# A change to a kernel

A Trainium2 kernel in raw Bass. Each change is traced through the code before it is run; then its result is given, and at the end why.

## The inputs

From the reference program:

~~~python
kernel_name = 'mk_gnn_preln_d1_gnn_r8_3e21d9'
~~~

The reference program's inputs, by name, type and shape:

~~~text
x: float32 [12500, 256]
src: int32 [212500]
dst: int32 [212500]
edge_attr_64: float32 [212500, 64]
edge_weight: float32 [212500]
L0_gnn_w1: float32 [64, 256]
L0_gnn_b1: float32 [256]
L0_gnn_w2: float32 [256, 256]
L0_gnn_b2: float32 [256]
L0_gnn_ln_w: float32 [256]
L0_gnn_ln_b: float32 [256]
L0_gnn_wq: float32 [256, 256]
L0_gnn_bq: float32 [256]
L0_gnn_wk: float32 [256, 256]
L0_gnn_bk: float32 [256]
L0_gnn_wv: float32 [256, 256]
L0_gnn_bv: float32 [256]
L0_gnn_wo: float32 [256, 256]
L0_gnn_bo: float32 [256]
L0_gnn_gate: float32 [1]
~~~

## The kernel

This version passes the check below. Parts that the changes do not touch are left out, as marked.

~~~python
from contextlib import ExitStack
import concourse.bass as bass
from concourse import mybir
F32 = mybir.dt.float32
BF16 = mybir.dt.bfloat16
I16 = mybir.dt.int16
I32 = mybir.dt.int32
ALU = mybir.AluOpType
ACT = mybir.ActivationFunctionType
AX_X = mybir.AxisListType.X
P = 128
N = 12500
E = 212500
H = 256
# ... lines 15 to 40 left out
NB = 9
# ... lines 42 to 47 left out
DEPTH = 8
UNITS = -(-((E + BUCKETS * (UNIT - 1)) // UNIT) // DEPTH) * DEPTH
# ... lines 50 to 53 left out
TAB = 3 * H
# ... lines 55 to 58 left out
LAG = 3
QLAG = 1
# ... lines 61 to 63 left out
QC = 7
QCHUNKS = BUCKETS // QC
QAHEAD = 4
def build(nc, x, src, dst, rbf, weight, w1, b1, w2, b2, ln_w, ln_b, wq, bq, wk, bk, wv, bv, wo, bo, gate, out):
# ... lines 68 to 71 left out
    with ExitStack() as ctx:
        def sb(name, shape, dt, stack=ctx):
            return stack.enter_context(nc.sbuf_tensor(name, shape, dt))
# ... lines 75 to 79 left out
        unit_bucket = sb("unit_bucket", [1, UNITS + 2 * DEPTH], I32)
        prep(nc, sem, x, src, dst, rbf, weight, w1, b1, w2, b2, ln_w, ln_b, wq, bq, wk, bk, wv, bv, wo, bo,
             gate, recs, table, queries, base, ident, iota1, wos, unit_bucket)
        aggr = sb("aggr", [P, BUCKETS + QLAG, H], F32)
        edges(nc, sem, recs, table, queries, ident, iota1, unit_bucket, aggr)
        finish(nc, sem, base, out, ident, wos, aggr)
def prep(nc, sem, x, src, dst, rbf, weight, w1, b1, w2, b2, ln_w, ln_b, wq, bq, wk, bk, wv, bv, wo, bo,
         gate, recs, table, queries, base, ident, iota1, wos, unit_bucket):
    with ExitStack() as st:
        def sb(name, shape, dt=F32):
            return st.enter_context(nc.sbuf_tensor(name, shape, dt))
        def ps(name, shape, dt=F32):
            return st.enter_context(nc.psum_tensor(name, shape, dt))
# ... lines 93 to 109 left out
        both = sb("both", [P, VBUCKETS // 2])
# ... lines 111 to 146 left out
        kvx = sb("kvx", [P, NB, TAB])
        qf = sb("qf", [P, NB, H])
        xnT = sb("xnT", [P, NB, 2, P])
        early = kvx[:].rearrange("p t f -> p (t f)")
# ... lines 151 to 165 left out
        rT_ps = ps("rT_ps", [P, 4 * P])
        hid_ps = [ps(f"hid_ps{h}", [P, 4 * P]) for h in range(2)]
        w_ps = [ps(f"w_ps{k}", [P, 2, H]) for k in range(2)]
        tq_ps = ps("tq_ps", [P, 4 * P])
        kv_ps = ps("kv_ps", [P, 4 * P])
        cs_ps = ps("cs_ps", [P, TMAX])
# ... lines 172 to 202 left out
        def _(sp):
# ... lines 204 to 221 left out
            def load(g, q, turned):
                if turned is not None:
                    sp.wait_ge(s["rbf_turned"], turned)
                of = rbf_v[:, g * GC:(g + 1) * GC, :] if isinstance(g, int) else rbf_v[:, bass.ds(g * GC, GC), :]
# ... lines 226 to 239 left out
        def _(pool):
# ... lines 241 to 266 left out
            for c in range(ZPIECES):
                pool.indirect_dma_start(pieces, bass.IndirectOffsetOnAxis(ap=last_piece[:, c:c + 1], axis=0),
# ... lines 269 to 274 left out
            def scatter(g, k):
# ... lines 276 to 280 left out
                for t in range(LASTC if tail else GC):
                    pool.indirect_dma_start(recs, bass.IndirectOffsetOnAxis(ap=slot_i[:, q, t:t + 1], axis=0),
                                            rows[:, q, t, :], None).then_inc(scattered[q], 16)
                if tail:
                    pool.indirect_dma_start(recs, bass.IndirectOffsetOnAxis(ap=slot_i[0:TAIL, q, LASTC:LASTC + 1], axis=0),
# ... lines 286 to 296 left out
        def _(dve):
# ... lines 298 to 306 left out
            dve.tensor_scalar(cut[:, 0:BUCKETS], ids[:, 0:BUCKETS], -1.0, 0.5, ALU.mult, ALU.add).then_inc(s["bucket_ready"], 1)
# ... lines 308 to 315 left out
            link(dve.tensor_scalar(worth, pair_i, float(PAIR - 1), 1.0, ALU.mult, ALU.add))
            def tally(m, q):
                dve.scalar_tensor_tensor(equal[:, q * CPAD:(q + 1) * CPAD], pair, ids[:, bass.ds(m, 1)], worth, ALU.is_equal, ALU.mult,
                                         accum_out=both[:, bass.ds(m, 1)]).then_inc(s["tallied"], 1)
# ... lines 320 to 336 left out
            dve.tensor_scalar(count[:, VBUCKETS:], count[:, VBUCKETS:], 0.5, None, ALU.mult).then_inc(s["tallied"], 1)
# ... lines 338 to 344 left out
            link(dve.scalar_tensor_tensor(run[:, 0:BUCKETS], units_f[:], float(UNIT), tq_ps[:, 0:BUCKETS], ALU.mult, ALU.add))
            link(dve.tensor_copy(fill_f[:], kv_ps[:, 0:BUCKETS]))
            dve.scalar_tensor_tensor(fill_f[:], units_f[:], float(UNIT), fill_f[:], ALU.mult, ALU.add).then_inc(s["filled_to"], 1)
            dve.wait_ge(s["ends_turned"], 1)
            link(dve.tensor_copy(end_col[:], cs_ps[0:BUCKETS, 0:1]))
            link(dve.tensor_scalar(last_unit[:], end_col[:], float(ZPIECES), -float(ZPIECES), ALU.mult, ALU.add))
            link(dve.tensor_scalar(last_unit[:], last_unit[:], 0.0, None, ALU.max))
            link(dve.tensor_scalar(full_pieces[:], cs_ps[0:BUCKETS, 3 * P:3 * P + 1], 1.0 / ZROWS, -1.0, ALU.mult, ALU.add))
            link(dve.scalar_tensor_tensor(full_pieces[:], last_unit[:], -1.0, full_pieces[:], ALU.mult, ALU.add))
            link(dve.tensor_scalar(piece_f[:], piece[0:BUCKETS, :], full_pieces[:, 0:1], float(UNITS * ZPIECES), ALU.is_le, ALU.mult))
# ... lines 355 to 357 left out
            def compare(b, m, chunk, nth):
# ... lines 359 to 362 left out
                dve.tensor_scalar(eq[:, m, 0:T], bucket[:, c0:c0 + T], ids[:, bass.ds(b, 1)], None, ALU.is_equal).then_inc(s["compared"], 1)
            def count_up(b, m, chunk, nth):
# ... lines 365 to 369 left out
                dve.tensor_tensor_scan(cs_ps[:, 0:T], eq[:, m, 0:T], eq[:, m, 0:T], run[:, bass.ds(b, 1)], ALU.add, ALU.max).then_inc(s["scanned"], 1)
            def settle(b, m, chunk, nth):
# ... lines 372 to 376 left out
                dve.tensor_copy(run[:, bass.ds(b, 1)], cs_ps[:, T - 1:T]).then_inc(s["settled"], 1)
# ... lines 378 to 383 left out
            def row_pick(n):
                if n > 1:
                    dve.wait_ge(s["row_summed"], n - 1)
                for c in range(RB // QB):
                    dve.wait_ge(s["row_ranked"], n * (RB // QB) + c + 1)
                    of = rank_ps[c][:, 0:QB * BUCKETS].rearrange("p (r b) -> p r b", r=QB)
                    dve.tensor_tensor(prod[:, n % 2, c * QB:(c + 1) * QB], eqT[:, n % 2, c * QB:(c + 1) * QB], of, ALU.mult).then_inc(s["row_prod"], 1)
# ... lines 391 to 400 left out
            dve.tensor_scalar(meta[:, :, 2], src_i, 1.0, 1.0, ALU.mult, ALU.add).then_inc(s["meta_ready"], 1)
            dve.wait_ge(s["edges_loaded"], 16 * 4)
            dve.tensor_scalar(meta[:, :, 1], dst_i, 1.0, 1.0, ALU.mult, ALU.add).then_inc(s["meta_ready"], 1)
# ... lines 404 to 414 left out
            for k, of in enumerate((kv_ps, tq_ps)):
                dve.tensor_scalar(unit_bucket[:, LAG + 1 + k * HU:LAG + 1 + (k + 1) * HU], of[0:1, 0:HU], float(BUCKETS - 1), None, ALU.min)
            dve.memset(unit_bucket[:, 0:LAG + 1], 0)
            dve.memset(unit_bucket[:, LAG + 1 + UNITS:], 0).then_inc(s["unit_ready"], 1)
# ... lines 419 to 432 left out
            def normaliser(i, lo, h):
# ... lines 434 to 436 left out
                dve.tensor_tensor(r2[:, h, 0:n], r0[:, h, 0:n], r0[:, h, 0:n], ALU.mult).then_inc(s["small"], 1)
                dve.wait_ge(s["small"], c + 1)
                dve.tensor_tensor(r2[:, h, 0:n], r2[:, h, 0:n], ve[:, h, 0:n], ALU.mult).then_inc(s["small"], 1)
                dve.wait_ge(s["small"], c + 2)
                dve.tensor_scalar(r2[:, h, 0:n], r2[:, h, 0:n], -0.5, 1.5, ALU.mult, ALU.add).then_inc(s["small"], 1)
                dve.wait_ge(s["small"], c + 3)
                dve.tensor_tensor(rs[:, h, 0:n], r0[:, h, 0:n], r2[:, h, 0:n], ALU.mult).then_inc(s["small"], 1)
                dve.wait_ge(s["small"], c + 4)
                dve.scalar_tensor_tensor(nb[:, h, 0:n], mv[:, h, 0:n, 0], -1.0, rs[:, h, 0:n], ALU.mult, ALU.mult).then_inc(s["small"], 1)
# ... lines 446 to 466 left out
            def finish_xn(i, lo, k):
                n = tiles_of(lo - 1)
                if k == 0:
                    dve.wait_ge(s["z_done"], i * NB if lo < BATCHES else BUCKETS)
                    dve.tensor_tensor(hg[:, 0:n], hg[:, 0:n], lnw_b[:].unsqueeze(1).to_broadcast([P, n, H]), ALU.mult).then_inc(s["lnw_done"], 1)
                if k == 2:
# ... lines 473 to 475 left out
                    dve.tensor_tensor(kvx[:, 0:n, 2 * H:3 * H], hg[:, 0:n], lnb_b[:].unsqueeze(1).to_broadcast([P, n, H]), ALU.add).then_inc(s["xn_done"], 1)
            def tables(i, lo, t):
                c = (i - 1) * NB + t
                dve.wait_ge(s["kv_done"], c + 1)
                dve.tensor_tensor(kvx[:, t, 0:2 * H], kv_ps[:, 0:2 * H], bkv_b[:], ALU.add).then_inc(s["kv_out"], 1)
# ... lines 481 to 524 left out
        def _(pe):
# ... lines 526 to 541 left out
            for n in range(P // RB):
                pe.wait_ge(s["row_eq"], n + 1)
                for c in range(RB // QB):
                    if n:
                        pe.wait_ge(s["row_prod"], (n - 1) * (RB // QB) + c + 1)
                    pe.matmul(rank_ps[c][:, 0:QB * BUCKETS], tri_inc[:], eqT[:, n % 2, c * QB:(c + 1) * QB].rearrange("p r b -> p (r b)"),
                              start=True, stop=False, skip_group_check=True)
                    for r in range(QB):
                        p = n * RB + c * QB + r
                        m = pe.matmul(rank_ps[c][:, r * BUCKETS:(r + 1) * BUCKETS], ident[:, p:p + 1].to_broadcast([P, P]), run[:, 0:BUCKETS],
                                      start=False, stop=(r == QB - 1), skip_group_check=True)
                    m.then_inc(s["row_ranked"], 1)
                for r in range(RB):
                    p = n * RB + r
                    m = pe.matmul(cs_ps[:, 2 * P:2 * P + BUCKETS], single[:, P - 1 - p:2 * P - 1 - p], eqT[:, n % 2, r], start=(p == 0), stop=(p == P - 1), skip_group_check=True)
# ... lines 557 to 560 left out
            def turn(g, k, i, final):
# ... lines 562 to 576 left out
            def filters(g, k, j):
# ... lines 578 to 581 left out
                for h in range(2):
                    for c in range(2):
                        m = pe.matmul(w_ps[j % 2][:, h, :], hid[:, k % 2, c, h, j * P:(j + 1) * P], w2s[:, c, :],
                                      start=(h == 0 and c == 0), stop=(c == 1), skip_group_check=True)
                m.then_inc(s["w_done"], 1)
            def node_turn(i, lo, t):
# ... lines 588 to 595 left out
                for k in range(2):
                    m = pe.transpose(tq_ps[:, k * P:(k + 1) * P], kvx[:, t, 2 * H + k * P:2 * H + (k + 1) * P], ident[:])
# ... lines 598 to 612 left out
            turn(0, 0, 0, False)
            turn(1, 1, 0, False)
# ... lines 615 to 617 left out
            def body(i, lo):
                end = lo == BODIES - 1
                for k in range(BODY):
# ... lines 621 to 629 left out
                    if more2:
                        turn(g + 2, k + 2, i, end and k + 2 == BODY - 1)
# ... lines 632 to 643 left out
        def _(act):
            def load_x(batch, lo):
                n = tiles_of(lo)
                if lo < BATCHES - 1:
                    rows_x = x[batch * NB * P:(batch + 1) * NB * P, :] if isinstance(batch, int) else x[bass.ds(batch * (NB * P), NB * P), :]
# ... lines 649 to 656 left out
            def tally(b, q, n):
                if n is not None:
                    act.wait_ge(s["counted"], n)
                act.activation(tallied[:, q * CPAD:(q + 1) * CPAD], bucket[:], ACT.Sign, bias=cut[:, bass.ds(b, 1)],
                               accum_out=above[:, bass.ds(b, 1)]).then_inc(s["counted"], 1)
# ... lines 662 to 668 left out
            act.activation(wkvs[:, :, H:2 * H], wkvs[:, :, H:2 * H], ACT.Copy, scale=gate_b[:, 0:1]).then_inc(s["gated"], 1)
            act.activation(bkv_b[:, H:2 * H], bkv_b[:, H:2 * H], ACT.Copy, scale=gate_b[:, 0:1]).then_inc(s["gated"], 1)
            act.wait_ge(s["meta_ready"], 4)
            def evacuate(g, k):
# ... lines 673 to 675 left out
                act.activation(rT[:, k % 2, :], rT_ps[:], ACT.Copy).then_inc(s["rT_out"], 1)
# ... lines 677 to 683 left out
            def place(g, k, i, lo):
# ... lines 685 to 687 left out
                act.activation(rows[:, q, :, H:REC], meta[:, bass.ds(g * GC, GC), :], ACT.Copy)
                act.activation(slot_i[:, q, :], pos[:, bass.ds(g * GC, GC)], ACT.Copy, bias=-1.0).then_inc(s["placed"], 1)
            def prepare(i, lo, k):
                n = tiles_of(lo)
                if k == 6:
                    act.wait_ge(s["small"], i * 10 + 5)
                    if lo >= 1:
                        act.wait_ge(s["xn_done"], i)
                if k in (6, 7):
                    for t in range(0, 5) if k == 6 else range(5, n):
                        act.activation(hg[:, t, :], xg[:, t, :], ACT.Relu, bias=nb[:, 0, t:t + 1], scale=rs[:, 0, t:t + 1]).then_inc(s["h_done"], 1)
                if k == 12:
                    act.wait_ge(s["base_done"], i + 1)
                    to = base[bass.ds(i * (NB * P), n * P), :].rearrange("(t p) f -> p t f", p=P)
                    act.dma_start(to, xg[:, 0:n, :]).then_inc(s["base_stored"], 16)
                if k == 13 and lo < BATCHES - 1:
                    act.wait_ge(s["base_stored"], i * 16 + 16)
                    load_x(i + 1, lo + 1)
                if k == 14:
                    act.wait_ge(s["small"], i * 10 + 10)
                if k in (14, 15):
                    for t in range(0, 5) if k == 14 else range(5, n):
                        act.activation(hg[:, t, :], hg[:, t, :], ACT.Identity, bias=nb[:, 1, t:t + 1], scale=rs[:, 1, t:t + 1]).then_inc(s["z_done"], 1)
            def store(i, lo):
                n = tiles_of(lo - 1)
                c = i * NB if lo < BATCHES else BUCKETS
                to = bass.ds((i - 1) * (NB * P), n * P)
                act.wait_ge(s["kv_out"], c)
                act.dma_start(table[to, :].rearrange("(t p) f -> p t f", p=P), kvx[:, 0:n, :]).then_inc(s["table_stored"], 16)
            def store_queries(i, lo):
                n = tiles_of(lo - 2)
                to = bass.ds((i - 2) * (NB * P), n * P)
                act.wait_ge(s["q_out"], (i - 1) * NB if lo <= BATCHES else BUCKETS)
                act.dma_start(queries[to, :].rearrange("(t p) f -> p t f", p=P), qf[:, 0:n, :]).then_inc(s["q_stored"], 16)
            evacuate(0, 0)
            silu(0, 0, 0)
            silu(0, 0, 1)
            evacuate(1, 1)
            settled = (0, BUCKETS, 2 * BUCKETS, 2 * BUCKETS + 100, 2 * BUCKETS + 200)
            def body(i, lo):
                end = lo == BODIES - 1
                for c, (begun, _) in enumerate(CHUNKS):
                    if lo == begun and c == 0:
                        act.wait_ge(s["first_placed"], 1)
                    elif lo == begun:
                        act.wait_ge(s["settled"], settled[c])
                for k in range(BODY):
                    g = i * BODY + k
                    t = TILE_SLOTS.index(k) if 1 <= lo <= BATCHES and k in TILE_SLOTS[:tiles_of(lo - 1)] else None
                    more, more2 = not (end and k + 1 >= BODY), not (end and k + 2 >= BODY)
                    if more:
                        silu(g + 1, k + 1, 0)
                    place(g, k, i, lo)
                    if more:
                        silu(g + 1, k + 1, 1)
                    if more2:
                        evacuate(g + 2, k + 2)
                    if t is not None:
                        act.wait_ge(s["xnt_ps"], (i - 1) * NB + t + 1)
                        act.activation(xnT[:, t].rearrange("p k e -> p (k e)"), tq_ps[:, 0:H], ACT.Copy).then_inc(s["xnt_sb"], 1)
                    if lo < BATCHES:
                        prepare(i, lo, k)
                    if k == BODY - 1 and 1 <= lo <= BATCHES:
                        store(i, lo)
                    if k == 4 and 2 <= lo <= BATCHES + 1:
                        store_queries(i, lo)
            bodies(act, body)
            act.wait_ge(s["base_stored"], 16 * BATCHES)
            act.wait_ge(s["table_stored"], 16 * BATCHES)
            act.wait_ge(s["q_stored"], 16 * BATCHES)
def edges(nc, sem, recs, table, queries, ident, iota1, unit_bucket, aggr):
    with ExitStack() as st:
        def sb(name, shape, dt=F32):
            return st.enter_context(nc.sbuf_tensor(name, shape, dt))
        def ps(name, shape, dt=F32):
            return st.enter_context(nc.psum_tensor(name, shape, dt))
        rec = sb("urec", [P, DEPTH, 2, REC])
        dst_i = sb("udst", [P, DEPTH, 2], I32)
        zeros_bf = sb("uzeros_bf", [P, H], BF16)
        kvx = sb("ukvx", [P, DEPTH, 2, TAB])
        iota_bf = sb("uiota_bf", [P, P], BF16)
        ohb = sb("uonehot_bf", [P, DEPTH, 2, P], BF16)
# ... lines 770 to 783 stand in the diff
            "qk_done", "phys_done", "scored", "weighted", "max_done", "exp_ready", "recip_done", "share_ready",
            "av_done", "ag_waited", "ag_done", "kept", "q_waited")}
        rec_in = [sem(f"u_rec_in{k}") for k in range(DEPTH)]
# ... lines 787 to 793 stand in the diff
        def bank(number):
            return ag_ps[:, bass.ds(nc.s_assert_within(number & (BANKS - 1), 0, BANKS - 1, skip_runtime_bounds_check_because="the mask leaves no more"), 1), 0:H].rearrange("p a f -> p (a f)")
        def turns(eng, body, asking=None):
            for k in range(DEPTH):
                body(k, k, 0, True, False)
            begin = 1
            if asking is not None:
                with eng.Fori(1, ASKING) as i:
                    for k in range(DEPTH):
                        asking(i, k)
                        body(i * DEPTH + k, k, i, False, False)
                begin = ASKING
                asking(ASKING, None)
            with eng.Fori(begin, TURNS - 1) as i:
                for k in range(DEPTH):
                    body(i * DEPTH + k, k, i, False, False)
            for k in range(DEPTH):
                body((TURNS - 1) * DEPTH + k, k, TURNS - 1, False, True)
        def ahead(fn, n, u, k, i, first, last):
            if not (last and k + n >= DEPTH):
                fn(u + n, (k + n) % DEPTH, i + (k + n) // DEPTH, first and k + n < DEPTH)
        def behind(fn, n, u, k, i, first):
            if not (first and k < n):
                fn(u - n, (k - n) % DEPTH, i - (k < n), first)
        block = st.enter_context(nc.Block())
        @block.sync
        def _(sp):
            sp.dma_start(aggr[:, QLAG:QLAG + QC, :], q_v[:, 0:QC, :]).then_inc(q_in, 16)
            def ask(i, k):
                if k == 0:
                    sp.wait_ge(q_in, i * 16 + 32)
                    sp.dma_start(aggr[:, bass.ds(i * QC + (QLAG + QAHEAD * QC), QC), :], q_v[:, bass.ds(i * QC + QAHEAD * QC, QC), :]).then_inc(q_in, 16)
            def unit(u, k, i, first, last):
                if not first:
                    sp.wait_ge(s["phys_done"], u - (DEPTH - 1))
                    sp.wait_ge(s["weighted"], u - (DEPTH - 1))
                    sp.wait_ge(s["cut_ready"], u - (DEPTH - 1))
                sp.dma_start(rec[:, k], rec_v[u] if isinstance(u, int) else rec_v[bass.ds(u, 1)].rearrange("a p j f -> p (a j) f")).then_inc(rec_in[k], 16)
                if first and k == DEPTH - 1:
                    sp.wait_ge(q_in, 16)
                    sp.dma_start(aggr[:, QLAG + QC:QLAG + QAHEAD * QC, :], q_v[:, QC:QAHEAD * QC, :]).then_inc(q_in, 16)
                    sp.wait_ge(q_in, 32)
                    sp.dma_start(aggr[:, QLAG + QAHEAD * QC:QLAG + (QAHEAD + 1) * QC, :], q_v[:, QAHEAD * QC:(QAHEAD + 1) * QC, :]).then_inc(q_in, 16)
            turns(sp, unit, ask)
        @block.gpsimd
        def _(pool):
            def gather(u, k, i, first):
                if first:
                    pool.wait_ge(s["blank"], u + 1)
                else:
                    pool.wait_ge(s["ag_done"], u - (DEPTH - 1))
                pool.wait_ge(s["dst_ready"], u + 1)
                pool.sem_inc(s["dst_waited"], 1)
                for j in range(2):
                    pool.indirect_dma_start(kvx[:, k, j, :], None, table,
                                            bass.IndirectOffsetOnAxis(ap=dst_i[:, k, j:j + 1], axis=0),
                                            bounds_check=NPAD - 1, oob_is_err=False).then_inc(kvx_in[k], 16)
            for k in range(GATHER_AHEAD):
                gather(k, k, 0, True)
            def unit(u, k, i, first, last):
                ahead(gather, GATHER_AHEAD, u, k, i, first, last)
            turns(pool, unit)
        @block.scalar
        def _(act):
            def destinations(u, k, i, first):
                act.wait_ge(rec_in[k], i * 16 + 16)
# ... lines 860 to 868 stand in the diff
                    act.wait_ge(s["ag_done"], u - (DEPTH - 1))
                for j in range(2):
                    m = act.activation(ohc[:, k, j, :], ohb[:, k, j, :], ACT.Copy, scale=rec[:, k, j, R_CUT:R_CUT + 1])
                m.then_inc(s["cut_ready"], 1)
            def share(u, k, i, first):
                act.wait_ge(s["recip_done"], u + 1)
                for j in range(2):
                    m = act.activation(oh[:, k, j, :], ohb[:, k, j, :], ACT.Copy, scale=rc[:, k % 2, j:j + 1])
                m.then_inc(s["share_ready"], 1)
            def exponent(u, k, i, first):
                q = k % 2
                act.wait_ge(s["max_done"], u + 1)
                if not (first and k < 2):
                    act.wait_ge(s["av_done"], u - 1)
                for j in range(2):
                    m = act.activation(ex[:, q, j, :], sc[:, q, j, :], ACT.Exp, bias=mx[:, q, j:j + 1], accum_out=sm[:, q, j:j + 1])
                m.then_inc(s["exp_ready"], 1)
            def keep(u, b):
                if isinstance(u, int) and u == 0:
                    act.wait_ge(s["zeroed"], 2)
                else:
                    act.wait_ge(s["ag_done"], u)
                    act.wait_ge(s["kept"], u)
                act.activation(aggr[:, bass.ds(b, 1), :].rearrange("p a f -> p (a f)"), bank(b + (BANKS - 1)), ACT.Copy).then_inc(s["kept"], 1)
# ... lines 893 to 899 stand in the diff
                if k == 0:
                    _, bucket_of[:] = nc.values_load_multi_w_load_instructions(
# ... lines 902 to 909 stand in the diff
                if not (first and k < LAG):
                    keep(u - LAG, bucket_of[k])
            turns(act, unit)
            share(UNITS - 2, DEPTH - 2, TURNS - 1, False)
            share(UNITS - 1, DEPTH - 1, TURNS - 1, False)
            _, rest = nc.values_load_multi_w_load_instructions(unit_bucket[0:1, UNITS + 1:UNITS + 1 + DEPTH], engines=[mybir.EngineType.Activation], min_val=0, max_val=BUCKETS - 1,
                        skip_runtime_bounds_check_because="the table was clamped to the last bucket where it was written")
            for n in range(LAG):
                keep(UNITS - LAG + n, rest[n])
            act.wait_ge(s["ag_done"], UNITS)
            act.activation(aggr[:, QLAG + BUCKETS - 1, :], ag_ps[:, (BUCKETS - 1) % BANKS, 0:H], ACT.Copy).then_inc(s["kept"], 1)
        @block.tensor
# ... lines 922 to 938 stand in the diff
                    pe.wait_ge(s["zeroed"], 2)
                elif not (isinstance(u, int) and u < 3):
                    pe.wait_ge(s["kept"], u - 2)
                pe.wait_ge(s["cut_ready"], u + 1)
                pe.wait_ge(s["phys_done"], u + 1)
                pe.sem_inc(s["ag_waited"], 1)
                pe.matmul(ag_ps[:, 0, 0:H] if former is None else bank(former + 1), zeros_bf[:, 0:P], zeros_bf[:], start=True, stop=True, skip_group_check=True)
                to = bank(b)
                for j in range(2):
                    pe.matmul(to, ohc[:, k, j, :], kvx[:, k, j, 2 * H:3 * H], start=False, stop=False, skip_group_check=True)
                pe.wait_ge(s["av_done"], u + 1)
                pe.wait_ge(s["share_ready"], u + 1)
                for j in range(2):
                    m = pe.matmul(to, oh[:, k, j, :], kvx[:, k, j, H:2 * H], start=False, stop=(j == 1), skip_group_check=True)
                m.then_inc(s["ag_done"], 1)
            for k in range(TURN_AHEAD):
# ... lines 955 to 974 stand in the diff
                    pe.sem_inc(s["q_waited"], 1)
                elif k is None:
                    pe.wait_ge(q_in, ASKING * 16 + 32)
                    pe.sem_inc(s["q_waited"], 1)
            turns(pe, unit, asked)
            _, rest = nc.values_load_multi_w_load_instructions(unit_bucket[0:1, UNITS:UNITS + DEPTH], engines=[mybir.EngineType.PE], min_val=0, max_val=BUCKETS - 1,
                        skip_runtime_bounds_check_because="the table was clamped to the last bucket where it was written")
            for n in range(LAG):
                aggregate(UNITS - LAG + n, DEPTH - LAG + n, rest[n], rest[n + 1], False)
        @block.vector
        def _(dve):
            def select(u, k, i, first):
                dve.wait_ge(rec_in[k], i * 16 + 16)
                if not first:
                    dve.wait_ge(s["cut_ready"], u - (DEPTH - 1))
                    dve.wait_ge(s["share_ready"], u - (DEPTH - 1))
                    dve.wait_ge(s["turned"], u - (DEPTH - 1))
                for j in range(2):
                    m = dve.tensor_scalar(ohb[:, k, j, :], iota_bf[:], rec[:, k, j, R_LOC:R_LOC + 1], None, ALU.is_equal)
                m.then_inc(s["onehot_ready"], 1)
            def query_key(u, k, i, first):
# ... lines 996 to 1002 stand in the diff
                q = k % 2
                dve.wait_ge(s["qk_done"], u + 1)
                if not (first and k < 2):
                    dve.wait_ge(s["exp_ready"], u - 1)
                dve.tensor_reduce(sc[:, q], kvx[:, k, :, 0:H].rearrange("p j (h d) -> p j h d", h=NH), AX_X, ALU.add).then_inc(s["scored"], 1)
            def weigh(u, k, i, first):
                q = k % 2
                dve.wait_ge(s["scored"], u + 1)
                dve.scalar_tensor_tensor(sc[:, q], sc[:, q], float(HD) ** -0.5, rec[:, k, :, R_CUT:R_CUT + 1].to_broadcast([P, 2, NH]), ALU.mult, ALU.mult).then_inc(s["weighted"], 1)
            def maximum(u, k, i, first):
                q = k % 2
                dve.wait_ge(s["weighted"], u + 1)
                dve.tensor_reduce(mx[:, q], sc[:, q], AX_X, ALU.max, negate=True).then_inc(s["max_done"], 1)
            def invert(u, k, i, first):
                q = k % 2
                dve.wait_ge(s["exp_ready"], u + 1)
                if not (first and k < 2):
                    dve.wait_ge(s["share_ready"], u - 1)
                dve.reciprocal(rc[:, q], sm[:, q]).then_inc(s["recip_done"], 1)
            def attend(u, k, i, first):
                q = k % 2
                dve.wait_ge(s["exp_ready"], u + 1)
                dve.tensor_tensor(kvx[:, k, :, H:2 * H].rearrange("p j (h d) -> p j h d", h=NH),
                                  kvx[:, k, :, H:2 * H].rearrange("p j (h d) -> p j h d", h=NH),
                                  ex[:, q].unsqueeze(3).to_broadcast([P, 2, NH, HD]), ALU.mult).then_inc(s["av_done"], 1)
            dve.tensor_copy(ident_bf[:], ident[:]).then_inc(s["narrow"], 1)
            dve.tensor_copy(iota_bf[:], iota1[:]).then_inc(s["narrow"], 1)
            for k in range(GATHER_AHEAD):
                dve.memset(kvx[:, k], 0.0).then_inc(s["blank"], 1)
            dve.wait_ge(s["narrow"], 2)
            for k in range(SELECT_AHEAD):
                select(k, k, 0, True)
            dve.memset(zeros_bf[:], 0.0).then_inc(s["zeroed"], 1)
            dve.memset(ag_ps[:], 0.0).then_inc(s["zeroed"], 1)
            for k in range(GATHER_AHEAD, DEPTH):
                dve.memset(kvx[:, k], 0.0).then_inc(s["blank"], 1)
            def unit(u, k, i, first, last):
                query_key(u, k, i, first)
                physical(u, k, i, first)
                ahead(select, SELECT_AHEAD, u, k, i, first, last)
                score(u, k, i, first)
                behind(invert, 1, u, k, i, first)
                weigh(u, k, i, first)
                maximum(u, k, i, first)
                behind(attend, 1, u, k, i, first)
            turns(dve, unit)
            U = UNITS
            before = (U - 1, DEPTH - 1, TURNS - 1, False)
            invert(*before)
            attend(*before)
def finish(nc, sem, base, out, ident, wos, aggr):
    with ExitStack() as st:
        def sb(name, shape, dt=F32):
            return st.enter_context(nc.sbuf_tensor(name, shape, dt))
        def ps(name, shape, dt=F32):
            return st.enter_context(nc.psum_tensor(name, shape, dt))
        ag = sb("fag", [P, 2, NG, H])
        agT = sb("fagT", [P, 2, 2, P])
        bs = sb("fbase", [P, 2, NG, H])
        ot = sb("fout", [P, 2, NG, H])
        t_ps = [ps(f"ft_ps{k}", [P, 4, P]) for k in range(2)]
        o_ps = [ps(f"fo_ps{k}", [P, 512]) for k in range(2)]
        s = {n: sem("f_" + n) for n in ("copied", "turned", "turned_out", "projected", "summed")}
        base_in = [sem(f"f_base_in{k}") for k in range(2)]
        stored = [sem(f"f_stored{k}") for k in range(2)]
        base_v = base.rearrange("(g t p) f -> g p t f", t=NG, p=P)
        out_v = out[0:(NGROUPS - 1) * NG * P, :].rearrange("(g t p) f -> g p t f", t=NG, p=P)
        PAIRS = NGROUPS // 2
        block = st.enter_context(nc.Block())
        def pairs(eng, body):
            for q in range(2):
                body(q, q, 0, True, False)
            with eng.Fori(1, PAIRS - 1) as i:
                for q in range(2):
                    body(i * 2 + q, q, i, False, False)
            for q in range(2):
                body(NGROUPS - 2 + q, q, PAIRS - 1, False, True)
        @block.sync
        def _(sp):
            def store(g, q):
                sp.wait_ge(s["summed"], g * NG + NG)
                to = out_v[g] if isinstance(g, int) else out_v[bass.ds(g, 1)].rearrange("a p t f -> p (a t) f")
                sp.dma_start(to, ot[:, q]).then_inc(stored[q], 16)
            def group(g, q, i, first, last):
                if not first:
                    store(g - 2, q)
                of = base_v[g] if isinstance(g, int) else base_v[bass.ds(g, 1)].rearrange("a p t f -> p (a t) f")
# ... lines 1090 to 1099 left out
        def _(act):
            def group(g, q, i, first, last):
                for t in range(NG):
# ... lines 1103 to 1106 left out
                    act.activation(agT[:, b], t_ps[b][:, 0:2, :], ACT.Copy).then_inc(s["turned_out"], 1)
            pairs(act, group)
        @block.tensor
        def _(pe):
# ... lines 1111 to 1119 left out
            def group(g, q, i, first, last):
                if first and q == 0:
                    transposed(0, 0, 0, True)
                for t in range(NG):
# ... lines 1124 to 1126 left out
                    elif not (last and q == 1):
# ... lines 1128 to 1136 left out
        def _(dve):
            def copy(g, q, first):
                if not first:
                    dve.wait_ge(s["turned"], g * NG - NG)
                of = aggr[:, QLAG + g * NG:QLAG + (g + 1) * NG, :] if isinstance(g, int) else aggr[:, bass.ds(g * NG + QLAG, NG), :]
                dve.tensor_copy(ag[:, q], of).then_inc(s["copied"], 1)
            def group(g, q, i, first, last):
                if first and q == 0:
                    copy(0, 0, True)
                if not (last and q == 1):
# ... lines 1147 to 1173 left out
~~~

## The check

Each version is built for the chip and then run in the instruction-level simulator with its race detector on. The run must end, and the outputs must be finite and agree with the reference within bounds. A version can fail by a data race, a semaphore race, a deadlock, NaN or inf, wrong values, a read of memory that it has not written, or a refusal by the build. The simulator fills memory that was never written with NaN and refuses most reads of bytes that still belong to an earlier tile.

## Change 1, to the kernel above

~~~diff
--- before.py
+++ after.py
@@ -770,14 +770,14 @@
         ident_bf = sb("uident_bf", [P, P], BF16)
         oh = sb("uonehot", [P, DEPTH, 2, P])
         ohc = sb("uonehot_cut", [P, DEPTH, 2, P])
-        ohT = sb("uonehotT", [P, 2, 2, P])
+        ohT = sb("uonehotT", [P, 4, 2, P])
         sc = sb("uscores", [P, 2, 2, NH])
         mx = sb("umax", [P, 2, 2])
         ex = sb("uexp", [P, 2, 2, NH])
         sm = sb("usum", [P, 2, 2])
         rc = sb("urecip", [P, 2, 2])
-        turn_ps = [ps(f"turn_ps{k}", [P, 4, P], BF16) for k in range(2)]
-        q_ps = [ps(f"uq_ps{k}", [P, 2, H]) for k in range(2)]
+        turn_ps = ps("turn_ps", [P, 8, P], BF16)
+        q_ps = [ps(f"uq_ps{k}", [P, 2, H]) for k in range(3)]
         ag_ps = ps("ag_ps", [P, BANKS, 512])
         s = {n: sem("u_" + n) for n in (
             "zeroed", "narrow", "blank", "dst_ready", "dst_waited", "onehot_ready", "cut_ready", "turned", "ohT_ready", "qe_done",
@@ -787,7 +787,7 @@
         q_in = sem("u_q_in")
         kvx_in = [sem(f"u_kvx_in{k}") for k in range(DEPTH)]
         TURNS = UNITS // DEPTH
-        GATHER_AHEAD, SELECT_AHEAD, TURN_AHEAD = 5, 4, 2
+        GATHER_AHEAD, SELECT_AHEAD, TURN_AHEAD, OUT_AHEAD, ASK_AHEAD = 5, 4, 3, 2, 2
         rec_v = recs.rearrange("(u p j) f -> u p j f", p=P, j=2)
         q_v = queries.rearrange("(b p) f -> p b f", p=P)
         ASKING = QCHUNKS - QAHEAD
@@ -860,9 +860,9 @@
                 act.activation(dst_i[:, k, :], rec[:, k, :, R_DST], ACT.Copy, bias=-1.0).then_inc(s["dst_ready"], 1)
             def evacuate(u, k, i, first):
                 act.wait_ge(s["turned"], u + 1)
-                if not (first and k < 2):
-                    act.wait_ge(s["qe_done"], u - 1)
-                act.activation(ohT[:, k % 2], turn_ps[k % 2][:, 0:2, :], ACT.Copy).then_inc(s["ohT_ready"], 1)
+                if not (first and k < 4):
+                    act.wait_ge(s["qe_done"], u - 3)
+                act.activation(ohT[:, k % 4], turn_ps[:, 0:2, :], ACT.Copy).then_inc(s["ohT_ready"], 1)
             def cut_off(u, k, i, first):
                 act.wait_ge(s["onehot_ready"], u + 1)
                 if not first:
@@ -893,7 +893,7 @@
             for k in range(GATHER_AHEAD):
                 destinations(k, k, 0, True)
             bucket_of = [None] * DEPTH
-            for k in range(TURN_AHEAD):
+            for k in range(OUT_AHEAD):
                 evacuate(k, k, 0, True)
                 cut_off(k, k, 0, True)
             def unit(u, k, i, first, last):
@@ -902,8 +902,8 @@
                         unit_bucket[0:1, 1:DEPTH + 1] if first else unit_bucket[0:1, bass.ds(u + 1, DEPTH)],
                         engines=[mybir.EngineType.Activation], min_val=0, max_val=BUCKETS - 1,
                         skip_runtime_bounds_check_because="the table was clamped to the last bucket where it was written")
-                ahead(evacuate, TURN_AHEAD, u, k, i, first, last)
-                ahead(cut_off, TURN_AHEAD, u, k, i, first, last)
+                ahead(evacuate, OUT_AHEAD, u, k, i, first, last)
+                ahead(cut_off, OUT_AHEAD, u, k, i, first, last)
                 ahead(destinations, GATHER_AHEAD, u, k, i, first, last)
                 behind(share, 2, u, k, i, first)
                 exponent(u, k, i, first)
@@ -922,17 +922,17 @@
         def _(pe):
             def turn(u, k, i, first):
                 pe.wait_ge(s["onehot_ready"], u + 1)
-                if not (first and k < 2):
-                    pe.wait_ge(s["ohT_ready"], u - 1)
+                if not (first and k == 0):
+                    pe.wait_ge(s["ohT_ready"], u)
                 for j in range(2):
-                    m = pe.transpose(turn_ps[k % 2][:, j, :], ohb[:, k, j, :], ident_bf[:])
+                    m = pe.transpose(turn_ps[:, j, :], ohb[:, k, j, :], ident_bf[:])
                 m.then_inc(s["turned"], 1)
             def query(u, k, b, first):
                 pe.wait_ge(s["ohT_ready"], u + 1)
-                if not (first and k < 2):
-                    pe.wait_ge(s["qk_done"], u - 1)
+                if not (first and k < 3):
+                    pe.wait_ge(s["qk_done"], u + 1 - (2 if k < 2 else 5 if k == 2 else 3))
                 for j in range(2):
-                    m = pe.matmul(q_ps[k % 2][:, j, :], ohT[:, k % 2, j, :], aggr[:, bass.ds(b + QLAG, 1), :].rearrange("p a f -> p (a f)"), start=(j == 0), stop=True, skip_group_check=True)
+                    m = pe.matmul(q_ps[k % 3][:, j, :], ohT[:, k % 4, j, :], aggr[:, bass.ds(b + QLAG, 1), :].rearrange("p a f -> p (a f)"), start=(j == 0), stop=True, skip_group_check=True)
                 m.then_inc(s["qe_done"], 1)
             def aggregate(u, k, former, b, begin):
                 if isinstance(u, int) and u == 0:
@@ -955,20 +955,22 @@
                 turn(k, k, 0, True)
             pe.wait_ge(q_in, 16)
             query(0, 0, 0, True)
-            near = [None] * (DEPTH + LAG + 2)
+            near = [None] * (DEPTH + LAG + 1 + ASK_AHEAD)
             def unit(u, k, i, first, last):
-                ahead(turn, TURN_AHEAD, u, k, i, first, last)
                 if k == 0:
                     _, near[:] = nc.values_load_multi_w_load_instructions(
-                        unit_bucket[0:1, 0:DEPTH + LAG + 2] if first else unit_bucket[0:1, bass.ds(u, DEPTH + LAG + 2)],
+                        unit_bucket[0:1, 0:DEPTH + LAG + 1 + ASK_AHEAD] if first else unit_bucket[0:1, bass.ds(u, DEPTH + LAG + 1 + ASK_AHEAD)],
                         engines=[mybir.EngineType.PE], min_val=0, max_val=BUCKETS - 1,
                         skip_runtime_bounds_check_because="the table was clamped to the last bucket where it was written")
-                if first and k == QC - 1:
-                    pe.wait_ge(q_in, 32)
-                if not (last and k + 1 >= DEPTH):
-                    query(u + 1, (k + 1) % DEPTH, near[k + LAG + 2], first and k + 1 < DEPTH)
                 if not (first and k < LAG):
                     aggregate(u - LAG, (k - LAG) % DEPTH, None if first and k == LAG else near[k], near[k + 1], first)
+                ahead(turn, TURN_AHEAD, u, k, i, first, last)
+                if first and k == 0:
+                    query(1, 1, near[LAG + 2], True)
+                if first and k == QC - ASK_AHEAD:
+                    pe.wait_ge(q_in, 32)
+                if not (last and k + ASK_AHEAD >= DEPTH):
+                    query(u + ASK_AHEAD, (k + ASK_AHEAD) % DEPTH, near[k + LAG + 1 + ASK_AHEAD], first and k + ASK_AHEAD < DEPTH)
             def asked(i, k):
                 if k == DEPTH - 2:
                     pe.wait_ge(q_in, i * 16 + 32)
@@ -996,7 +998,7 @@
                 q = k % 2
                 dve.wait_ge(s["qe_done"], u + 1)
                 dve.wait_ge(kvx_in[k], i * 32 + 32)
-                dve.tensor_tensor(kvx[:, k, :, 0:H], q_ps[q][:], kvx[:, k, :, 0:H], ALU.mult).then_inc(s["qk_done"], 1)
+                dve.tensor_tensor(kvx[:, k, :, 0:H], q_ps[k % 3][:], kvx[:, k, :, 0:H], ALU.mult).then_inc(s["qk_done"], 1)
             def physical(u, k, i, first):
                 dve.tensor_tensor(kvx[:, k, :, 2 * H:3 * H], rec[:, k, :, 0:H], kvx[:, k, :, 2 * H:3 * H], ALU.mult).then_inc(s["phys_done"], 1)
             def score(u, k, i, first):
~~~

### Trace

1. The diff, hunk by hunk.
- Hunk 1: `ohT` goes from 2 to 4 slots; `turn_ps` becomes one bf16 tile `[P, 8, P]`; `q_ps` goes from 2 to 3 tiles.
- Hunk 2: `TURN_AHEAD` 3, new `OUT_AHEAD` 2, `ASK_AHEAD` 2.
- Hunk 3: `evacuate` writes `ohT[:, k % 4]`, reads the single `turn_ps`, waits `qe_done >= u - 3`.
- Hunks 4, 5: the ScalarE prologue and loop use `OUT_AHEAD`, the same value 2.
- Hunk 6: `turn` waits `ohT_ready >= u`; `query` uses `q_ps[k % 3]`, `ohT[:, k % 4]` and a `qk_done` wait that depends on k.
- Hunk 7: `near` grows from 13 to 14 values; the TensorE unit becomes aggregate(u-3), turn(u+3), query(u+2); an extra `query(1, ...)`; the `q_in >= 32` wait moves from k = 6 to k = 5.
- Hunk 8: `query_key` reads `q_ps[k % 3]`.

2. PSUM space. `turn_ps` is 8·128·2 = 2048 bytes, one bank. Each `q_ps` is 2·256·4 = 2048 bytes. New total 1 + 3 = 4 banks plus `ag_ps`. The old total was two 1 KiB `turn_ps` tiles and two banks plus `ag_ps`. `number & (BANKS - 1)` makes `BANKS` a power of two, and 8 would have left no room, so it is at most 4: 8192 + 8192 = 16384 bytes, which fits the 16 KiB exactly. SBUF grows by 2·2·128·4 = 2048 bytes per partition; the total cannot be formed, since `REC` and `BUCKETS` are left out.

3. Single `turn_ps`. Can turn(u) overwrite what evacuate(u-1) still reads? evacuate(v) brings `ohT_ready` to v+1, so `pe.wait_ge(s["ohT_ready"], u)` holds turn(u) until evacuate(u-1) is complete. evacuate(u) waits `turned >= u + 1`, raised by the second transpose. The Trainium skill, "TensorE: Matmul & The Clock Gate", states that matmuls finish in program order, so this covers both transposes. The bank alternates strictly between the two engines.

4. `ohT` slots. `DEPTH` 8 is a multiple of 4, so slot k % 4 was last used by unit u-4. query(u-4) brings `qe_done` to u-3, the value waited for. The skip covers units 0 to 3 only, since `ahead` passes `first and k + n < DEPTH`. query(u) waits `ohT_ready >= u + 1`. Both directions are closed.

5. `q_ps[k % 3]` with k running 0..7: slots 0,1,2,0,1,2,0,1, then again from 0. The previous user of the slot: k = 0 follows k = 6, distance 2; k = 1 follows k = 7, distance 2; k = 2 follows k = 5, distance 5; k = 3..7 distance 3. query_key(v) brings `qk_done` to v+1, so the need is u+1-distance, which is `u + 1 - (2 if k < 2 else 5 if k == 2 else 3)`. Numbers: query(8) waits 7 (unit 6), query(9) waits 8 (unit 7), query(10) waits 6 (unit 5), query(11) waits 9 (unit 8). The reader takes the same slot, k % 3, after `qe_done >= u + 1`.

6. Order of `qe_done`. Prologue query(0); unit 0 issues query(1) then query(2); unit u issues query(u+2); the last turn stops at k + 2 >= 8, so the last is UNITS-1. One increment per unit, in order. `turned`: prologue 0, 1, 2, then u+3, one per unit.

7. Indices into `near`. Writes start at `LAG + 1 + k * HU`, so unit v's bucket is at `unit_bucket[v + 4]`. `near[k + LAG + 1 + ASK_AHEAD]` is entry u+6, unit u+2; `near[LAG + 2]` is entry 5, unit 1. The largest index is 7 + 6 = 13 of 14. The last load starts at UNITS-8 and ends at UNITS+5, inside UNITS+16 and written by `memset(unit_bucket[:, LAG + 1 + UNITS:], 0)`. One more value is loaded into TensorE registers; the register budget is not given in the Trainium skill.

8. Deadlock, prologue. turn(1) needs evacuate(0), which needs turn(0); turn(2) needs evacuate(1), which needs turn(1) and sits behind cut_off(0), waiting only on select(0). select 0..3 come in the VectorE prologue. `destinations` 0..4 wait on `rec_in`. Unit 0: turn(3) needs evacuate(2), first in ScalarE unit 0, which needs turn(2). No cycle.

9. Deadlock, steady state. TensorE unit u: aggregate(u-3) needs `kept >= u - 5` (keep(u-6), ScalarE unit u-3), share(u-3) (ScalarE unit u-1), attend(u-3) (VectorE unit u-2). ScalarE unit u-1 starts with evacuate(u+1), needing turn(u+1) from TensorE unit u-2; cut_off(u+1) needs `ag_done >= u - 6`. turn(u+3) needs select(u+3) from VectorE unit u-1, which needs query(u-1) from TensorE unit u-3, and evacuate(u+2) from ScalarE unit u. That needs turn(u+2) from unit u-1, query(u-2), and the end of ScalarE unit u-1: exponent(u-1) from VectorE unit u-1, keep(u-4) needing `ag_done >= u - 4`. The gather for VectorE unit u-1 needs `ag_done >= u - 8`. query(u+2) needs at most query_key(u), which needs query(u) and gather(u). Every wait points to earlier TensorE work.

10. Does keep overwrite a query row that is still to be read? keep(v, b) reads `bucket_of[k]`, entry v+4, and writes `aggr[b_v]`; queries read `aggr[b + QLAG]`. Row b_v holds the query of bucket b_v - 1, used by units before v. keep(v) waits `ag_done >= v`. Aggregate now precedes the queries in its unit: aggregate(v-1) is in unit v+2, after query(v+3) in unit v+1, and it also waits `av_done >= v`, which follows query(v-1). The readers are complete.

11. Do queries read rows before the DMA lands? First turn: with buckets in rising order and each holding a unit, unit v has bucket at most v. Chunk 0 covers buckets 0..6. query(7) is issued at k = 5, after `pe.wait_ge(q_in, 32)` at `k == QC - ASK_AHEAD` = 5. That value covers buckets 7..27; each DMA on `q_in` is issued after a wait on the earlier ones, so the value is unambiguous.

12. Later turns. `asked` is unchanged: at turn i, k = 6, `q_in >= i * 16 + 32` covers buckets up to 27 + 7i. Queries before that point reach unit 8i+7 under the earlier wait, buckets up to 20 + 7i; after it, up to unit 8i+15. With 12500/128 → 98 buckets and 212500 edges in units of 256 (`u p j`, j = 2), a bucket holds about 2168 edges, 8 to 9 units, so unit 8i+15 is near bucket i+1, far below 27 + 7i. With `ASKING` = 14 - 4 = 10, the wait for 192 covers all chunks. `ask` at turn i issues only after `q_in >= i * 16 + 32`, and its increments pass that value while TensorE waits; whether the old placement relative to `q_waited` matters lies in unchanged lines.

13. Weighing. No printed wait is short, and no cycle appears. The riskiest new access is the matmul into `q_ps[k % 3]` at the wrap k = 0, 1, closed by the `qk_done` wait with distance 2; next the single `turn_ps`, closed by `ohT_ready >= u`. The remaining risk is a build refusal on SBUF space or registers, which the printed lines cannot decide. A pass is expected.

Verdict before the run: it passes the check (chance of passing: 80 in 100).

### Result

The version passed the check. It also gave the right result on a Trainium2 chip.

## Why change 1 passed

A near version failed with a data race:

~~~text
PsumBankConflict: PSUM bank conflict (core 0): Activation READ(turn_ps) and the earlier PE WRITE(turn_ps) both use PSUM bank 0, partitions 0-31, and nothing orders them: the earlier instruction is PE instruction #5880 and engine Activation is only synchronized with PE instructions through #5878.
Prior Instruction I-21432 :  PE Matmult out=[dt.bfloat16@turn_ps_set+640:[[1024, 128], [1, 128]]] in=[dt.bfloat16@uident_bf_set:[[128, 128], [1, 128]], dt.bfloat16@uonehot_bf_set+384:[[2048, 128], [1, 128]]] start_tensor_calc=True stop_tensor_calc=True is_transpose=True tile_size=(128, 128) tile_position=(0, 0)  update:S[u_turned]++1
[cut]
~~~

From that version to this one (the hunks that bear on the fault; 6 others are left out):

~~~diff
--- before.py
+++ after.py
@@ -777,5 +777,5 @@
         sm = sb("usum", [P, 2, 2])
         rc = sb("urecip", [P, 2, 2])
-        turn_ps = ps("turn_ps", [P, 2, 4, P], BF16)
+        turn_ps = ps("turn_ps", [P, 8, P], BF16)
         q_ps = [ps(f"uq_ps{k}", [P, 2, H]) for k in range(3)]
         ag_ps = ps("ag_ps", [P, BANKS, 512])
@@ -863,5 +863,5 @@
                 if not (first and k < 4):
                     act.wait_ge(s["qe_done"], u - 3)
-                act.activation(ohT[:, k % 4], turn_ps[:, k % 2, 0:2, :], ACT.Copy).then_inc(s["ohT_ready"], 1)
+                act.activation(ohT[:, k % 4], turn_ps[:, 0:2, :], ACT.Copy).then_inc(s["ohT_ready"], 1)
             def cut_off(u, k, i, first):
                 act.wait_ge(s["onehot_ready"], u + 1)
@@ -924,8 +923,8 @@
             def turn(u, k, i, first):
                 pe.wait_ge(s["onehot_ready"], u + 1)
-                if not (first and k < 2):
-                    pe.wait_ge(s["ohT_ready"], u - 1)
+                if not (first and k == 0):
+                    pe.wait_ge(s["ohT_ready"], u)
                 for j in range(2):
-                    m = pe.transpose(turn_ps[:, k % 2, j, :], ohb[:, k, j, :], ident_bf[:])
+                    m = pe.transpose(turn_ps[:, j, :], ohb[:, k, j, :], ident_bf[:])
                 m.then_inc(s["turned"], 1)
             def query(u, k, b, first):
~~~

The most exposed place is `turn_ps`, which the change folds into one tile of 8·128·2 = 2048 bytes per partition, one PSUM bank. The Trainium skill, "PSUM — Partial Sum Buffer", gives the rule: two engines on one bank and quadrant at once collide, even on disjoint columns, so the guard must go by bank.

The near version kept two slots, `turn_ps[:, k % 2, j, :]`, inside a `[P, 2, 4, P]` tile, also 2048 bytes, with the old wait `ohT_ready >= u - 1`. That wait covers evacuate(u-2), the last reader of the same bytes, but lets turn(u) write while evacuate(u-1) reads the other half. The message fits: the write at element offset 640 = 512 + 128 is slot 1, j = 1, and ScalarE is synchronized only through #5878, two before #5880. The pair is likely turn(1) against evacuate(0). In the original kernel the same wait stood over two separate `turn_ps` tiles, which likely lay in different banks.

Here `pe.wait_ge(s["ohT_ready"], u)` holds turn(u) until evacuate(u-1) has completed, and `act.wait_ge(s["turned"], u + 1)` holds evacuate(u) until both transposes are done. Only turn(0) skips the wait, so the two engines alternate on the bank.

The trace in hindsight. Step 3 decided it: `pe.wait_ge(s["ohT_ready"], u)` with `turned >= u + 1` makes the two engines alternate on the one bank found in step 2. The pass settles the doubts on SBUF space (step 2) and on TensorE registers for 14 `near` values (step 7). Step 2 inferred `BANKS` from the mask; steps 11 and 12 rested on a left-out `BUCKETS` and on assumed rising bucket order. Step 13 ranked `q_ps[k % 3]` above `turn_ps`, while the near version failed at `turn_ps`.

To carry over. When PSUM slots that TensorE writes and ScalarE reads are merged into one tile, add up its bytes per partition; if the slots share a 2 KiB bank, check that each write waits for the previous read of the bank, not only of its own slot.
